# A change to a kernel

A Trainium2 kernel in raw Bass. Each change is traced through the code before it is run; then its result is given, and at the end why.

## The inputs

From the reference program:

~~~python
kernel_name = 'mk_xattn_ffn_d2_seqx_r4_0e161b'
~~~

The reference program's inputs, by name, type and shape:

~~~text
x: float32 [16, 128, 256]
ctx_1024: float32 [16, 128, 256]
mask_Bx1x1xS2_ik0: int32 [16, 1, 1, 128]
L0_xattn_Wq: float32 [256, 256]
L0_xattn_bq: float32 [256]
L0_xattn_Wk: float32 [256, 256]
L0_xattn_bk: float32 [256]
L0_xattn_Wv: float32 [256, 256]
L0_xattn_bv: float32 [256]
L0_xattn_gamma: float32 [256]
L0_xattn_beta: float32 [256]
L0_ffn_Wr: float32 [8, 256]
L0_ffn_br: float32 [8]
L0_ffn_Wl1: float32 [8, 256, 1024]
L0_ffn_bl1: float32 [8, 1024]
L0_ffn_Wl2: float32 [8, 512, 256]
L0_ffn_bl2: float32 [8, 256]
L0_ffn_biases_N: float32 [8]
L1_xattn_Wq: float32 [256, 1024]
L1_xattn_Wk: float32 [256, 1024]
L1_xattn_Wv: float32 [256, 1024]
L1_xattn_Wk_ip: float32 [256, 1024]
L1_xattn_Wv_ip: float32 [256, 1024]
L1_xattn_Wk_ap: float32 [256, 1024]
L1_xattn_Wv_ap: float32 [256, 1024]
L1_xattn_Wo: float32 [1024, 256]
L1_xattn_bo: float32 [256]
L1_xattn_rel_k: float32 [33, 64]
L1_xattn_rel_v: float32 [33, 64]
L1_xattn_alpha: float32 []
L1_xattn_beta: float32 []
L1_ffn_w1: float32 [1024, 256]
L1_ffn_conv_w: float32 [1024, 1, 3]
L1_ffn_conv_b: float32 [1024]
L1_ffn_w2: float32 [256, 1024]
~~~

## The kernel

This version passes the check below. Parts that the changes do not touch are left out, as marked.

~~~python
from contextlib import ExitStack
import itertools
import numpy as np
import concourse.bass as bass
from concourse import mybir
F32 = mybir.dt.float32
BF16 = mybir.dt.bfloat16
I32 = mybir.dt.int32
U32 = mybir.dt.uint32
ALU = mybir.AluOpType
ACT = mybir.ActivationFunctionType
X = mybir.AxisListType.X
P = 128
NB = 16
D = 256
# ... lines 16 to 37 left out
        self.eng, self.sem, self.per, self.n, self.base = eng, sem, per, 0, 0
# ... lines 39 to 88 left out
def layer0(nc, t, shared):
    with ExitStack() as ctx:
# ... lines 91 to 104 left out
        def sem(name):
            shared["semaphores"].append(nc.alloc_semaphore(name=name))
            return shared["semaphores"][-1]
# ... lines 108 to 111 left out
        ident, before, ones = cst("ident"), cst("before"), cst("ones")
# ... lines 113 to 128 left out
        x_res = [sb(f"a_xr{p}", [P, D]) for p in range(2)]
# ... lines 130 to 188 left out
        s_res = [sem(f"a_res{p}") for p in range(2)]
        s_x1out = [sem(f"a_x1out{p}") for p in range(2)]
        names = ("keep var rstd xn t_mm t_sb q_mm q_sb k_mm k_sb v_mm v_sb s_mm s_max s_exp p_mm p_sb pv_mm ot_sb ot_mm att var1 rstd1 "
                 "x1 var2 rstd2 xn1 t1_mm t1_sb r_mm score esc pos_mm chosen prefix slot res")
        g = {n: sem("a_" + n) for n in names.split()}
# ... lines 194 to 198 left out
        l_norm, l_out, l_choose, l_list, l_fin = (sem("al_" + n) for n in "norm out choose list final".split())
# ... lines 200 to 225 left out
        def there(b):
            return not isinstance(b, int) or 0 <= b < NB
# ... lines 228 to 247 left out
        def _(sp):
# ... lines 249 to 260 left out
            def load_residual(b, p):
                since(sp, g["x1"], b - 1)
                sp.dma_start(x_res[p][:, :], rows_of(t["x"], b)).then_inc(s_res[p], 16)
                sp.dma_start(c_res[p][:, :], rows_of(t["ctx"], b)).then_inc(s_res[p], 16)
# ... lines 265 to 297 left out
        def _(pool):
# ... lines 299 to 314 left out
            def residual(b, i, p):
                pool.wait_ge(s_res[p], 32 * (i + 1))
                nc.gpsimd.tensor_tensor(c_res[p][:, :], c_res[p][:, :], bv[:, :], ALU.add)
                nc.gpsimd.tensor_tensor(x_res[p][:, :], x_res[p][:, :], beta[:, :], ALU.add).then_inc(g["res"], 1)
# ... lines 319 to 323 left out
            def masks(b, p):
# ... lines 325 to 328 left out
                nc.gpsimd.tensor_scalar(masked[p][:, :], mask_in[p][:, :], 0.0, cst("masked"), ALU.is_equal, ALU.mult)\
# ... lines 330 to 578 left out
        def _(dve):
# ... lines 580 to 594 left out
            def norm_rows(b, p):
                dve.wait_ge(g["rstd"], b + 1)
                since(dve, g["t_mm"], b - 1)
                nc.vector.tensor_scalar(xn[p][:, :], x_in[p][:, :], agg[:, 0, 0:1], rstd[:, 0, 1:2], ALU.subtract, ALU.mult)\
# ... lines 599 to 602 left out
            def keys(b, p):
# ... lines 604 to 606 left out
                for c in range(KD):
                    ins = nc.vector.scalar_tensor_tensor(kT[:, c, :, :], M[1][:, c * P:(c + 1) * P].unsqueeze(1).to_broadcast([P, 2, P]),
                                                         bk[:, c:c + 1], keep[p][:, :, :], ALU.add, ALU.mult)
# ... lines 610 to 622 left out
            def attention_out(done):
                out.wait(done)
                nc.vector.tensor_tensor(att[:, :, :], o[:, :, 0:DH0], den[:, :].unsqueeze(2).to_broadcast([P, NH, DH0]), ALU.mult)\
                    .then_inc(g["att"], 1)
            def out_rows(b, p):
                if isinstance(b, int) and b == 0:
                    dve.wait_ge(s_later, LATER_READY)
                dve.wait_ge(g["res"], b + 1)
# ... lines 631 to 638 left out
            def rows_scaled(b):
                dve.wait_ge(g["rstd1"], b + 1)
                return out.add(nc.vector.scalar_tensor_tensor(attf, attf, agg[:, 1, 0:1], gamma[:, :], ALU.subtract, ALU.mult))
            def rows_out(b, i, p, done):
                since(dve, s_x1out[p], 16 * i)
                out.wait(done)
                nc.vector.scalar_tensor_tensor(x1[p][:, :], attf, rstd[:, 1, 1:2], x_res[p][:, :], ALU.mult, ALU.add)\
# ... lines 646 to 651 left out
            def rows_normal(b, i, p):
                dve.wait_ge(g["rstd2"], b + 1)
                since(dve, s_sc[p], 32 * i)
                nc.vector.tensor_scalar(xn1[p][:, :], x1[p][:, :], agg[:, 2, 0:1], rstd[:, 2, 1:2], ALU.subtract, ALU.mult)\
# ... lines 656 to 686 left out
            def list_rows(b, done):
                place.wait(done)
                return place.add(nc.vector.tensor_tensor(picked_row[:, :, :], hot(b),
                                                         at_row[:, :].unsqueeze(1).to_broadcast([P, TOPK, NE]), ALU.mult))
# ... lines 691 to 759 left out
            fin(nc.vector.tensor_tensor(cmp8[:, :, :], cst("upto").rearrange("p (a b) -> p a b", a=NE),
                                        ntile[:, :].unsqueeze(1).to_broadcast([P, NE, NE]), ALU.mult))
            fin(nc.vector.tensor_reduce(tile_end[:, :], cmp8[:, :, :], X, ALU.add))
            fin(nc.vector.tensor_tensor(tile_start[:, :], tile_end[:, :], ntile[:, :], ALU.subtract))
            fin(nc.vector.scalar_tensor_tensor(shift[:, :], tile_start[:, :], -float(P), cst("list"), ALU.mult, ALU.add))
# ... lines 765 to 772 left out
            fin(nc.vector.tensor_tensor(cmpt[:, :, :], cmpt[:, :, :], shift[:, :].unsqueeze(1).to_broadcast([P, N_TILES, NE]), ALU.mult))
            fin(nc.vector.tensor_reduce(tr[:, :], cmpt[:, :, :], X, ALU.add))
            fin(nc.vector.scalar_tensor_tensor(tr[:, :], tt[:, :], float(P), tr[:, :], ALU.mult, ALU.add))
# ... lines 776 to 782 left out
def experts(nc, t, shared):
    with ExitStack() as ctx:
# ... lines 785 to 788 left out
        def sem(name):
            shared["semaphores"].append(nc.alloc_semaphore(name=name))
            return shared["semaphores"][-1]
# ... lines 792 to 810 left out
        Y = ps("b_Y", [P, D])
# ... lines 812 to 816 left out
        s_out = [sem(f"b_out_{p}") for p in range(2)]
        names = "rt_mm rt_sb g_mm u_mm bias_sb w_gate w_up silu hid y_mm y_sb"
        g = {n: sem("b_" + n) for n in names.split()}
# ... lines 820 to 831 left out
        def there(n):
            return not isinstance(n, int) or 0 <= n < N_TILES
        block = ctx.enter_context(nc.Block())
        @block.sync
        def _(sp):
# ... lines 837 to 841 left out
            def store(n, p):
                sp.wait_ge(g["y_sb"], n + 1)
                sp.dma_start(t["expert_out"][bass.ds(n * P, P)], out[p][:, :]).then_inc(s_out[p], 16)
# ... lines 845 to 860 left out
            sp.wait_ge(s_out[0], 16 * ((N_TILES + 1) // 2))
            sp.wait_ge(s_out[1], 16 * (N_TILES // 2))
# ... lines 863 to 900 left out
        def _(pe):
# ... lines 902 to 925 left out
            def steps(n, i, p):
# ... lines 927 to 935 left out
                for k in range(KH):
                    w = w2[:, bass.ds(e, 1), k, :].rearrange("p o n -> p (o n)")
                    ins = nc.tensor.matmul(Y[:, :], hidT[p][:, k, :], w, start=(k == 0), stop=(k == KH - 1))
                ins.then_inc(g["y_mm"], 1)
            by_tile(steps)(pe)
        @block.vector
        def _(dve):
            dve.wait_ge(shared["s_experts"], shared["experts_ready"])
            def combine():
# ... lines 945 to 948 left out
                lk.add(nc.vector.tensor_tensor(chances.rearrange("p (b k) e -> p b k e", b=NB), onehot[:, :, :, :],
                                               shared["escore"][:, :, :].unsqueeze(2).to_broadcast([P, NB, TOPK, NE]), ALU.mult))
                lk(nc.vector.tensor_tensor(shifts, flat, shared["shift"][:, :].unsqueeze(1).to_broadcast([P, NB * TOPK, NE]), ALU.mult))
# ... lines 952 to 957 left out
                lk(nc.vector.tensor_tensor(weights[:, :, :], val, tot.unsqueeze(2).to_broadcast([P, NB, TOPK]), ALU.mult))
# ... lines 959 to 970 left out
            def hidden(n, p):
                since(dve, g["y_mm"], n - 1)
                dve.wait_ge(g["silu"], n + 1)
                apart(dve, g["u_mm"], n + 1)
                for m in range(KH):
                    ins = nc.vector.scalar_tensor_tensor(hidT[p][:, m, :], U[p][:, m, :], bias[p][:, KH + m:KH + m + 1], gate[p][:, m, :],
                                                         ALU.add, ALU.mult)
# ... lines 978 to 990 left out
            def steps(n, i, p):
# ... lines 992 to 1002 left out
                since(dve, s_out[p], 16 * i)
                apart(dve, g["y_mm"], n + 1)
                nc.vector.tensor_tensor(out[p][:, :], Y[:, :], b2[:, bass.ds(e_out, 1), :].rearrange("p o n -> p (o n)"), ALU.add)\
# ... lines 1006 to 1009 left out
MH = HID // P
# ... lines 1011 to 1067 left out
class Front:
    def __init__(self, nc, t, shared, sb):
        def sem(name):
            shared["semaphores"].append(nc.alloc_semaphore(name=name))
            return shared["semaphores"][-1]
# ... lines 1073 to 1085 left out
        self.l_norm, self.l_in, self.l_pool = (sem("dl_" + n) for n in "norm in pool".split())
        self.g = {n: sem("d_" + n) for n in "var rstd xn inv1 rnd xi xt_mm row1_mm".split()}
# ... lines 1088 to 1090 left out
    def inverse_std(self, pool, b):
# ... lines 1092 to 1097 left out
        nc.gpsimd.tensor_scalar(rstd[:, 2:3], agg[:, 0:1], rstd[:, 1:2], -1.0, ALU.mult, ALU.mult).then_inc(self.g["rstd"], 1)
# ... lines 1099 to 1106 left out
    def rounded(self, act, b):
# ... lines 1108 to 1120 left out
    def units(self, dve, b, p):
# ... lines 1122 to 1126 left out
        lk(nc.vector.tensor_scalar(self.unit1[p][:, :], self.peak1[:, :], FLOOR, 1.0 / LEVELS, ALU.max, ALU.mult))
        since(dve, self.g["rnd"], b)
        nc.vector.reciprocal(self.inv1[:, :], self.unit1[p][:, :]).then_inc(self.g["inv1"], 1)
def attention1(nc, t, shared):
    with ExitStack() as ctx:
# ... lines 1132 to 1135 left out
        def sem(name):
            shared["semaphores"].append(nc.alloc_semaphore(name=name))
            return shared["semaphores"][-1]
# ... lines 1139 to 1232 left out
        names = "filled emptied pick x2 var rstd xn x2b s_mm s_sub s_exp share soft tails bandv pv_mm o_mm o_sb y_mm x3"
        g = {n: sem("c_" + n) for n in names.split()}
        l_front, l_sum, l_pool = (sem("cl_" + n) for n in "front sum pool".split())
# ... lines 1236 to 1241 left out
        def sheared(d, at, step, parts, width):
            part, head, _ = d.ap
            return bass.AP(d.tensor, d.offset + at, [[part[0] + step, parts], [head[0], NH], [1, width]])
# ... lines 1245 to 1254 left out
        def there(b):
            return not isinstance(b, int) or b < NB
# ... lines 1257 to 1348 left out
        def _(pool):
# ... lines 1350 to 1369 left out
            def normalise(b, p, h):
                hs = slice(h * HS, (h + 1) * HS)
                pool.wait_ge(g["share"], 2 * b + h + 1)
                for s, (a, z) in enumerate(STREAMS):
                    ins = nc.gpsimd.tensor_tensor(soft[p][:, hs, a:z], soft[p][:, hs, a:z],
                                                  share[:, s, hs].unsqueeze(2).to_broadcast([P, HS, z - a]), ALU.mult)
                ins.then_inc(g["soft"], 1)
            def tails(b, p):
                pool.wait_ge(g["soft"], 2 * b + 2)
                since(pool, g["bandv"], b)
                nc.gpsimd.tensor_tensor(far[:, :, :], soft[p][:, :, 0:TEXT],
                                        cst("behind_band").unsqueeze(1).to_broadcast([P, NH, TEXT]), ALU.mult).then_inc(g["tails"], 1)
# ... lines 1382 to 1393 left out
            for m in range(MH):
                for k in range(3):
                    nc.gpsimd.tensor_scalar(shared["tap"][:, m, k, :], cst("halves"), taps[:, m, k:k + 1], None, ALU.mult)
# ... lines 1397 to 1413 left out
        def _(act):
# ... lines 1415 to 1429 left out
            def short_keys():
                def step(u, first):
# ... lines 1432 to 1442 left out
                step(0, True)
                with act.Fori(1, MT1 // 2) as u:
                    step(u, False)
# ... lines 1446 to 1475 left out
            def attended(b):
                since(act, g["y_mm"], b)
# ... lines 1478 to 1541 left out
            feed.rounded(act, 0)
            attended(NB - 1)
            feed.normal(act, 1, 1)
            feed.rounded(act, 1)
        @block.tensor
        def _(pe):
# ... lines 1548 to 1648 left out
            def output(b):
# ... lines 1650 to 1653 left out
                ins.then_inc(g["y_mm"], 1)
# ... lines 1655 to 1723 left out
        def _(dve):
# ... lines 1725 to 1727 left out
            def rows(b, i, p):
# ... lines 1729 to 1732 left out
                front(nc.vector.scalar_tensor_tensor(x_in[p][:, :], picked[p][0][:, :], w[0], x_in[p][:, :], ALU.mult, ALU.add))
                since(dve, g["x2b"], b - 1)
                nc.vector.scalar_tensor_tensor(x2[p][:, :], picked[p][1][:, :], w[1], x_in[p][:, :], ALU.mult, ALU.add)\
# ... lines 1736 to 1740 left out
            def rows_normal(b, p):
                dve.wait_ge(g["rstd"], b + 1)
                nc.vector.tensor_scalar(xn[p][:, :], x2[p][:, :], agg[p][:, 0:1], rstd[p][:, 1:2], ALU.subtract, ALU.mult)\
# ... lines 1744 to 1770 left out
            def shares(b, p, h):
# ... lines 1772 to 1779 left out
                nc.vector.tensor_tensor(share[:, :, hs], share[:, :, hs], coef[:, :, hs], ALU.mult).then_inc(g["share"], 1)
# ... lines 1781 to 1784 left out
            def output(b, i, p):
                dve.wait_ge(g["y_mm"], b + 1)
# ... lines 1787 to 1800 left out
            nc.vector.tensor_tensor(steps_v[:, :], steps_v[:, :], first_row[:, :], ALU.subtract).then_inc(s_steps, 1)
            nc.vector.tensor_copy(first_v[:, :], relT["v"][:, 0:1].to_broadcast([P, P])).then_inc(s_steps, 1)
            dve.wait_ge(s_ffn, 32)
            for k in two:
                nc.vector.tensor_reduce(wsum[:, k:k + 1], wf[k], X, ALU.add, apply_absolute_value=True).then_inc(s_sums, 1)
            dve.wait_ge(s_setup, 1)
            nc.vector.memset(coef[:, 0, :], 1.0).then_inc(s_alpha, 1)
            for s in range(1, NS):
                nc.vector.tensor_scalar(coef[:, s, :], tanhs[:, s - 1:s].to_broadcast([P, NH]), 1.0, None, ALU.add).then_inc(s_alpha, 1)
            dve.wait_ge(s_alpha, NS)
            link = Link(dve, l_ffn, 8)
            dve.wait_ge(s_total, 1)
            link(nc.vector.tensor_scalar(wunit[:, :], O[0][:, 0, 0:2], 1.0 / W_N, FLOOR, ALU.mult, ALU.max))
            link(nc.vector.reciprocal(wscale[:, :], wunit[:, :]))
            for k in two:
                link(nc.vector.tensor_scalar(wf[k], wf[k], wscale[:, k:k + 1], ROUND, ALU.mult, ALU.add))
                link(nc.vector.tensor_scalar(wf[k], wf[k], -ROUND, -1.0, ALU.add, ALU.max))
                link(nc.vector.tensor_scalar(shared["ffn"][k], wf[k], 1.0, None, ALU.min))
            dve.wait_ge(s_fold, 1)
            nc.vector.tensor_tensor(bo[:, :], S[:, HS:HS + KD, :].rearrange("p k n -> p (k n)"), bo[:, :], ALU.add).then_inc(s_folded, 1)
            def steps(b, i, p, first, last):
                less_max(b, i, p, 0)
                if back(b - 2):
                    output(b - 2, i - 1, p)
                if there(b + 2):
                    rows(b + 2, i + 1, p)
                if not first:
                    ends(b - 1, 1 - p)
                if there(b + 2):
                    rows_normal(b + 2, p)
                less_max(b, i, p, 1)
                for h in range(2):
                    shares(b, p, h)
            by_batch(steps)(dve)
            feed.statistics(dve, 0, 0, 0)
            output(NB - 2, NPAIR - 1, 0)
            ends(NB - 1, 1)
            feed.units(dve, 0, 0)
            feed.statistics(dve, 1, 0, 1)
            feed.units(dve, 1, 1)
            output(NB - 1, NPAIR - 1, 1)
def feed_forward(nc, t, shared, out):
    with ExitStack() as ctx:
        def sb(name, shape, dt=F32):
            return ctx.enter_context(nc.sbuf_tensor(name, shape, dt))
        def ps(name, shape, dt=F32):
            return ctx.enter_context(nc.psum_tensor(name, shape, dt))
        def sem(name):
            shared["semaphores"].append(nc.alloc_semaphore(name=name))
            return shared["semaphores"][-1]
        const = shared["const"]
        def cst(name):
            a, z = CONST_AT[name]
            return const[:, a:z]
        ident = cst("ident")
        two = range(2)
        wunit, tap = shared["ffn_unit"], shared["tap"]
        w1, w2 = (w.rearrange("p (k n) -> p k n", k=k) for w, k in zip(shared["ffn"], (KD, MH)))
        ident_b = sb("d_ident", [P, P], BF16)
        cbias = sb("d_cbias", [P, MH])
        front = shared["front"]
        unit1, xi, round_up = front.unit1, front.xi, front.round_up
        x_res = [sb(f"d_xr{p}", [P, D]) for p in two]
        xiT = sb("d_xiT", [P, KD, P], BF16)
        row1 = sb("d_row1", [P, P])
        row2 = sb("d_row2", [P, P])
        hp = [sb(f"d_hp{p}", [P, MH, P + 2]) for p in two]
        act_h = [sb(f"d_act{p}", [P, MH // 2, P, 2]) for p in two]
        whole = sb("d_whole", [P, MH, P])
        top = sb("d_top", [P, P])
        peak2, unit2, inv2 = sb("d_peak2", [P, 1]), sb("d_unit2", [P, 1]), sb("d_inv2", [P, 1])
        gi = sb("d_gi", [P, MH, P], BF16)
        step = [sb(f"d_step{p}", [P, 1]) for p in two]
        res = [sb(f"d_res{p}", [P, D]) for p in two]
        H = ps("d_H", [P, MH, P])
        CV = [ps(f"d_CV{k}", [P, 512]) for k in range(4)]
        Y = ps("d_Y", [P, 512])
        R = ps("d_R", [P, 4, P])
        XT, (R1, R2, TT) = R[:, 0, :].bitcast(BF16), (R[:, k, :] for k in range(1, 4))
        s_w = sem("d_weights")
# ... lines 1881 to 1887 stand in the diff
            return slice(h * MH // 4, (h + 1) * MH // 4), slice(h * MH // 2, (h + 1) * MH // 2)
        s_res = [sem(f"d_res{p}") for p in two]
        s_out = [sem(f"d_out{p}") for p in two]
        names = "xt_sb row1_sb h_mm h cv_mm silu top tt_mm unit2 inv2 row2_mm row2_sb scaled rounded gi step y_mm y_sb y"
        g = {**front.g, **{n: sem("d_" + n) for n in names.split()}}
        def by_batch(steps):
            def run(eng):
                for b in range(-3, 4):
                    steps(b, b // 2, b % 2)
                with eng.Fori(2, NB // 2 - 3) as i:
                    for p in range(2):
                        steps(i * 2 + p, i, p)
                for b in range(NB - 6, NB + 2):
                    steps(b, b // 2, b % 2)
            return run
        def there(b):
            return not isinstance(b, int) or 0 <= b < NB
        def ahead(b):
            return isinstance(b, int) and b in two
        def rows_of(d, b):
            return d[bass.ds(b, 1)].rearrange("o p d -> (o p) d")
        def tiles_of(half):
            return [(half * 2 + u + cross * MH // 2, cross, CV[half * 2 + cross][:, u * P:(u + 1) * P]) for u in two for cross in two]
        block = ctx.enter_context(nc.Block())
        @block.sync
        def _(sp):
            def load_residual(b, p):
# ... lines 1915 to 1921 stand in the diff
            def steps(b, i, p):
                if there(b + 6):
                    front.load(sp, b + 6, p)
                if there(b):
                    load_residual(b, p)
                if there(b - 2):
                    store(b - 2, p)
            by_batch(steps)(sp)
            for p in two:
                sp.wait_ge(s_out[p], 16 * (NB // 2))
        @block.gpsimd
        def _(pool):
            def output_step(b, p):
                apart(pool, g["unit2"], b + 1)
                nc.gpsimd.tensor_scalar(step[p][:, :], unit2[:, :], wunit[:, 1:2], None, ALU.mult).then_inc(g["step"], 1)
            def output(b, i, p):
                pool.wait_ge(g["y_sb"], b + 1)
                pool.wait_ge(s_res[p], 16 * (i + 1))
                nc.gpsimd.tensor_tensor(res[p][:, :], res[p][:, :], x_res[p][:, :], ALU.add).then_inc(g["y"], 1)
            nc.gpsimd.tensor_copy(ident_b[:, :], ident).then_inc(s_id, 1)
            for p in two:
                nc.gpsimd.memset(hp[p][:, :, 0:1], 0.0).then_inc(s_pad, 1)
                nc.gpsimd.memset(hp[p][:, :, P + 1:P + 2], 0.0).then_inc(s_pad, 1)
# ... lines 1945 to 1951 stand in the diff
                if there(b + 5):
                    front.inverse_std(pool, b + 5)
            by_batch(steps)(pool)
        @block.scalar
        def _(act):
            def rows_sb(b):
                act.wait_ge(g["row1_mm"], b + 1)
                since(act, g["h_mm"], b)
                nc.scalar.activation(xiT[:, :, :], XT.rearrange("p (k n) -> p k n", k=KD), ACT.Copy).then_inc(g["xt_sb"], 1)
            def steps_sb(b):
                act.wait_ge(g["row1_mm"], b + 1)
                since(act, g["h"], b)
                nc.scalar.activation(row1[:, :], R1, ACT.Copy, scale=wunit[:, 0:1]).then_inc(g["row1_sb"], 1)
            def activate(b, p, half):
                if isinstance(b, int) and b == 0 and half == 0:
                    act.wait_ge(s_w, 16)
                act.wait_ge(g["cv_mm"], 2 * b + half + 1)
                since(act, g["rounded"], b - 1)
                for m, _, region in tiles_of(half):
                    ins = nc.scalar.activation(act_h[p][:, m // 2, :, m % 2], region, ACT.Silu, bias=cbias[:, m:m + 1])
                ins.then_inc(g["silu"], 1)
            def scales_sb(b):
                act.wait_ge(g["row2_mm"], b + 1)
                since(act, g["scaled"], b)
                nc.scalar.activation(row2[:, :], R2, ACT.Copy).then_inc(g["row2_sb"], 1)
            def last_columns(p):
                for h in two:
                    blocks, columns = parts_of(h)
                    act.wait_ge(last_scaled, h + 1)
                    nc.scalar.activation(whole[:, columns, :].rearrange("p (a u) n -> p a u n", u=2),
                                         act_h[p][:, blocks, :, :].rearrange("p a n u -> p a u n"), ACT.Identity, bias=round_up[:, 0:1]).then_inc(last_rounded, 1)
            def whole_columns(b, p):
                act.wait_ge(g["scaled"], b + 1)
                since(act, g["gi"], b)
                nc.scalar.activation(whole[:, :, :].rearrange("p (a u) n -> p a u n", u=2),
                                     act_h[p][:, :, :, :].rearrange("p a n u -> p a u n"), ACT.Identity, bias=round_up[:, 0:1]).then_inc(g["rounded"], 1)
            def output(b, i, p):
                act.wait_ge(g["y_mm"], b + 1)
                since(act, s_out[p], 16 * i)
                act.wait_ge(g["step"], b + 1)
                nc.scalar.activation(res[p][:, :], Y[:, 0:D], ACT.Copy, scale=step[p][:, 0:1]).then_inc(g["y_sb"], 1)
            def steps(b, i, p):
                if there(b - 1):
                    scales_sb(b - 1)
                if there(b + 2):
                    rows_sb(b + 2)
# ... lines 1998 to 2004 stand in the diff
                    last_columns(1 - p)
                elif there(b - 1):
                    whole_columns(b - 1, 1 - p)
                if there(b + 1):
                    activate(b + 1, 1 - p, 0)
                if there(b + 4) and not ahead(b + 4):
                    front.normal(act, b + 4, p)
                if there(b + 1):
                    activate(b + 1, 1 - p, 1)
            by_batch(steps)(act)
        @block.tensor
        def _(pe):
            pe.wait_ge(s_id, 1)
            def transposes(b, p):
                pe.wait_ge(g["xi"], b + 1)
                if there(b - 3):
                    pe.wait_ge(g["unit2"], b - 2)
                else:
                    since(pe, g["row1_sb"], b)
                for c in range(KD):
                    ins = nc.tensor.transpose(XT[:, c * P:(c + 1) * P], xi[p][:, c * P:(c + 1) * P], ident_b[:, :])
                ins.then_inc(g["xt_mm"], 1)
                nc.tensor.matmul(R1, unit1[p][:, 0:1].to_broadcast([P, P]), ident, start=True, stop=True).then_inc(g["row1_mm"], 1)
            def hidden(b):
                pe.wait_ge(g["xt_sb"], b + 1)
                since(pe, g["h"], b)
                for m in range(MH):
                    for c in range(KD):
                        ins = nc.tensor.matmul(H[:, m, :], w1[:, c, m * P:(m + 1) * P], xiT[:, c, :], start=(c == 0), stop=(c == KD - 1))
                ins.then_inc(g["h_mm"], 1)
            def convolve(b, p, half):
                if half == 0:
                    pe.wait_ge(g["h"], b + 1)
                apart(pe, g["silu"], 2 * (b - 1) + half + 1)
                tiles = tiles_of(half)
                for u, k in itertools.product(two, range(3)):
                    for m, cross, region in tiles[2 * u:2 * u + 2]:
                        for a in two:
                            r, c = a * HALF, (a ^ cross) * HALF
                            ins = nc.tensor.matmul(region[c:c + HALF, :], tap[r:r + HALF, m, k, :], hp[p][r:r + HALF, m, k:k + P],
                                                   start=(k == 0), stop=(k == 2), tile_position=(r, c))
                ins.then_inc(g["cv_mm"], 1)
            def highest(b):
                pe.wait_ge(g["top"], b + 1)
                if there(b + 2):
                    pe.wait_ge(g["row1_sb"], b + 3)
                else:
                    pe.wait_ge(g["row2_sb"], b)
                nc.tensor.transpose(TT, top[:, :], ident).then_inc(g["tt_mm"], 1)
            def scales(b):
                pe.wait_ge(g["inv2"], b + 1)
                nc.tensor.matmul(R2, inv2[:, 0:1].to_broadcast([P, P]), ident, start=True, stop=True).then_inc(g["row2_mm"], 1)
            def output(b):
                if not final(b):
                    pe.wait_ge(g["gi"], b + 1)
                since(pe, g["y_sb"], b)
                for m in range(MH):
                    if final(b) and m % (MH // 2) == 0:
                        pe.wait_ge(last_gi, 1 + m // (MH // 2))
                    ins = nc.tensor.matmul(Y[:, 0:D], gi[:, m, :], w2[:, m, :], start=(m == 0), stop=(m == MH - 1))
                ins.then_inc(g["y_mm"], 1)
            def steps(b, i, p):
                if there(b + 1):
                    convolve(b + 1, 1 - p, 0)
                if there(b + 2):
                    hidden(b + 2)
                if there(b):
                    highest(b)
                if there(b + 1):
                    convolve(b + 1, 1 - p, 1)
                if there(b + 3):
                    transposes(b + 3, 1 - p)
                if there(b):
                    scales(b)
                if there(b - 1):
                    output(b - 1)
            by_batch(steps)(pe)
        @block.vector
        def _(dve):
            out_l = Link(dve, l_out, 1)
            def hidden(b, p):
                dve.wait_ge(g["h_mm"], b + 1)
                dve.wait_ge(g["row1_sb"], b + 1)
                since(dve, g["cv_mm"], 2 * (b - 1))
                nc.vector.tensor_tensor(hp[p][:, :, 1:P + 1], H[:, :, :], row1[:, :].unsqueeze(1).to_broadcast([P, MH, P]), ALU.mult)\
                    .then_inc(g["h"], 1)
            def highest(b, p):
                dve.wait_ge(g["silu"], 2 * b + 2)
                since(dve, g["tt_mm"], b)
                nc.vector.tensor_reduce(top[:, :], act_h[p][:, :, :, :].rearrange("p a n u -> p n a u"), mybir.AxisListType.XY, ALU.max, apply_absolute_value=True)\
                    .then_inc(g["top"], 1)
            def scales(b, p):
                out_l.begin(b)
                dve.wait_ge(g["tt_mm"], b + 1)
                out_l(nc.vector.tensor_reduce(peak2[:, :], TT, X, ALU.max))
                since(dve, g["step"], b)
                nc.vector.tensor_scalar(unit2[:, :], peak2[:, :], FLOOR, 1.0 / LEVELS, ALU.max, ALU.mult).then_inc(g["unit2"], 1)
                dve.wait_ge(g["unit2"], b + 1)
                since(dve, g["row2_mm"], b)
                nc.vector.reciprocal(inv2[:, :], unit2[:, :]).then_inc(g["inv2"], 1)
            def scaled(b, p):
                dve.wait_ge(g["row2_sb"], b + 1)
                nc.vector.tensor_tensor(act_h[p][:, :, :, :], act_h[p][:, :, :, :],
                                        row2[:, :].unsqueeze(1).unsqueeze(3).to_broadcast([P, MH // 2, P, 2]), ALU.mult)\
                    .then_inc(g["scaled"], 1)
            def last_scales(p):
                dve.wait_ge(g["row2_sb"], NB)
                for h in two:
                    blocks, _ = parts_of(h)
                    nc.vector.tensor_tensor(act_h[p][:, blocks, :, :], act_h[p][:, blocks, :, :],
                                            row2[:, :].unsqueeze(1).unsqueeze(3).to_broadcast([P, MH // 4, P, 2]), ALU.mult)\
                        .then_inc(last_scaled, 1)
            def last_columns():
                dve.wait_ge(g["y_mm"], NB - 1)
                for h in two:
                    _, columns = parts_of(h)
                    dve.wait_ge(last_rounded, h + 1)
                    nc.vector.tensor_scalar(gi[:, columns, :], whole[:, columns, :], -ROUND, LEVELS, ALU.add, ALU.min).then_inc(last_gi, 1)
            def whole_columns(b, p):
                dve.wait_ge(g["rounded"], b + 1)
                since(dve, g["y_mm"], b)
# ... lines 2126 to 2136 stand in the diff
                if there(b):
                    scales(b, p)
                if final(b - 1):
                    last_columns()
                elif there(b - 1):
                    whole_columns(b - 1, 1 - p)
                if there(b + 5):
                    front.statistics(dve, b + 5, i + 2 + p, 1 - p)
# ... lines 2145 to 2150 stand in the diff
def release_semaphores(nc, shared):
    nc.clear_and_free_semaphores(shared["semaphores"])
    nc.all_engine_barrier()
    shared["semaphores"] = []
def build(nc, t, out, phases="ABC"):
    with ExitStack() as ctx:
        def sb(name, shape, dt=F32):
            return ctx.enter_context(nc.sbuf_tensor(name, shape, dt))
        shared = {
            "const": sb("const", [P, CONST_W]),
            "mhalf": sb("mhalf", [P, 1]),
            "onehot": sb("onehot", [P, NB, TOPK, NE]),
            "escore": sb("escore", [P, NB, NE]),
            "shift": sb("shift", [P, NE]),
            "slots": sb("slots", [P, NB, TOPK]),
            "weights": sb("weights", [P, NB, TOPK]),
            "tile_rows": sb("tile_rows", [P, NB, TOPK], I32),
            "tile_expert": sb("tile_expert", [P, N_TILES], I32),
            "tile_row": sb("tile_row", [P, N_TILES], I32),
            "semaphores": [],
            "s_experts": ctx.enter_context(nc.semaphore("s_experts")),
            "s_layer1": ctx.enter_context(nc.semaphore("s_layer1")),
            "s_short": ctx.enter_context(nc.semaphore("s_short")),
            "short": sb("short_context", [P, KD * NB * NSHORT]),
            "s_text_out": [ctx.enter_context(nc.semaphore(f"s_text_out{k}")) for k in range(TEXT_BANKS)],
            "early": sb("early", [P, len(L1_EARLY) * KD * INNER + NE * D]),
        }
        size = KD * INNER
        shared["layer1"] = weights = {}
        for n, name in enumerate(L1_EARLY):
            weights[name] = shared["early"][:, n * size:(n + 1) * size].rearrange("p (k n) -> p k n", n=INNER)
        def load_layer1(eng, part):
            n = len(L1_EARLY) * size // LAYER1_PARTS
            eng.dma_start(shared["early"][:, bass.ds(part * n, n)], t["L1_early"][:, bass.ds(part * n, n)]).then_inc(shared["s_layer1"], 16)
        shared["load_layer1"] = load_layer1
        shared["b2"] = shared["early"][:, len(L1_EARLY) * size:].rearrange("p (e d) -> p e d", e=NE)
        t["lists"] = nc.dram_tensor("expert_lists", (NE * ROWS_E, D), F32, kind="Internal").ap()
        t["expert_out"] = nc.dram_tensor("expert_out", (N_TILES * P, D), F32, kind="Internal").ap()
        t["x1"] = nc.dram_tensor("rows_after_attention", (NB, P, D), F32, kind="Internal").ap()
        t["x3"] = nc.dram_tensor("rows_after_attention_1", (NB, P, D), F32, kind="Internal").ap()
        t["values"] = [nc.dram_tensor(f"values{s}", (NB * n, INNER), F32, kind="Internal").ap() for s, n in enumerate(ROWS_OF)]
        t["prob_rows"] = [nc.dram_tensor(f"prob_rows{p}", (P, NH, BANDW), F32, kind="Internal").ap() for p in range(2)]
        with ExitStack() as moe:
            for name, shape in (("w1", [P, NE, KD, 2 * HE]), ("w2", [P, NE, KH, D]), ("b1", [P, NE, 2 * KH])):
                shared[name] = moe.enter_context(nc.sbuf_tensor("moe_" + name, shape, F32))
            def load_experts(eng, e, half):
                s = shared["s_experts"]
                def one(a):
                    return a[bass.ds(e, 1)]
                rows = slice(half * P, (half + 1) * P)
                eng.dma_start(shared["w1"][:, bass.ds(e, 1), half, :], one(t["L0_Wl1"])[:, rows].rearrange("e p n -> p e n")).then_inc(s, 16)
                ks = slice(half * KH // 2, (half + 1) * KH // 2)
                eng.dma_start(shared["w2"][:, bass.ds(e, 1), ks, :].rearrange("p o k n -> p (o k) n"),
                              one(t["L0_Wl2"])[:, half * HE // 2:(half + 1) * HE // 2].rearrange("e (k p) n -> p (e k) n", p=P)).then_inc(s, 16)
            shared["experts_ready"] = 16 * 4 * NE
            shared["load_experts"] = load_experts
            layer0(nc, t, shared)
            release_semaphores(nc, shared)
            experts(nc, t, shared)
        shared["ffn"] = [sb(f"ffn_w{k}", [P, W_N // P], BF16)[:, :] for k in range(2)]
        shared["tap"] = sb("ffn_tap", [P, MH, 3, HALF])
        shared["ffn_unit"] = sb("ffn_unit", [P, 2])
        shared["front"] = Front(nc, t, shared, sb)
        layer1(nc, t, shared, out)
def transposed_context(a):
    a = a.reshape(-1, KD, P).transpose(2, 1, 0)
    return a.reshape(P, -1)
def crossed_halves(a):
    a = a.reshape(2, MH // 2, 2, HALF, -1)
    return np.stack([a[0], a[1][:, ::-1]]).reshape(HID, -1)
def layout1(L1_xattn_Wq, L1_xattn_Wk, L1_xattn_Wv, L1_xattn_Wk_ip, L1_xattn_Wv_ip, L1_xattn_Wk_ap, L1_xattn_Wv_ap, L1_xattn_Wo,
            L1_xattn_bo, L1_xattn_rel_k, L1_xattn_rel_v, L1_xattn_alpha, L1_xattn_beta, L1_ffn_w1, L1_ffn_conv_w, L1_ffn_conv_b,
            L1_ffn_w2):
    early = {"Wq": L1_xattn_Wq, "Wk0": L1_xattn_Wk, "Wk1": L1_xattn_Wk_ip, "Wk2": L1_xattn_Wk_ap, "Wv0": L1_xattn_Wv, "Wv1": L1_xattn_Wv_ip}
    return {
        "L1_early": np.stack([early[n].reshape(KD, P, INNER) for n in L1_EARLY]).transpose(2, 0, 1, 3).reshape(P, -1),
        "L1_Wv0": L1_xattn_Wv, "L1_Wv2": L1_xattn_Wv_ap, "L1_Wo": L1_xattn_Wo, "L1_bo": L1_xattn_bo,
        "L1_relk": np.concatenate([L1_xattn_rel_k.T] * 2), "L1_relv": np.concatenate([L1_xattn_rel_v.T] * 2),
        "L1_relv_rows": np.concatenate([L1_xattn_rel_v[1:]] * BH), "L1_relv_first": L1_xattn_rel_v[0],
        "L1_alphas": np.stack([L1_xattn_alpha, L1_xattn_beta]),
# ... lines 2231 to 2262 left out
~~~

## The check

Each version is built for the chip and then run in the instruction-level simulator with its race detector on. The run must end, and the outputs must be finite and agree with the reference within bounds. A version can fail by a data race, a semaphore race, a deadlock, NaN or inf, wrong values, a read of memory that it has not written, or a refusal by the build. The simulator fills memory that was never written with NaN and refuses most reads of bytes that still belong to an earlier tile.

## Change 1, to the kernel above

~~~diff
--- before.py
+++ after.py
@@ -1881,7 +1881,7 @@
         s_pad = sem("d_pad")
         s_id = sem("d_id")
         l_out = sem("dl_out")
-        last_scaled, last_rounded, last_gi = (sem("d_last_" + n) for n in "scaled rounded gi".split())
+        last_scaled, last_rounded, last_gi, last_y = (sem("d_last_" + n) for n in "scaled rounded gi y".split())
         def final(b):
             return isinstance(b, int) and b == NB - 1
         def parts_of(h):
@@ -1915,7 +1915,10 @@
                 since(sp, g["y"], b - 1)
                 sp.dma_start(x_res[p][:, :], rows_of(t["x3"], b)).then_inc(s_res[p], 16)
             def store(b, p):
-                sp.wait_ge(g["y"], b + 1)
+                if final(b):
+                    sp.wait_ge(last_y, 1)
+                else:
+                    sp.wait_ge(g["y"], b + 1)
                 sp.dma_start(rows_of(out, b), res[p][:, :]).then_inc(s_out[p], 16)
             front.load(sp, 2, 0)
             sp.dma_start(cbias[:, :], t["L1_conv_b"]).then_inc(s_w, 16)
@@ -1945,7 +1948,7 @@
             def steps(b, i, p):
                 if there(b + 3) and not ahead(b + 3):
                     front.whole_rows(pool, b + 3, 1 - p)
-                if there(b - 2):
+                if there(b - 2) and not final(b - 2):
                     output(b - 2, i - 1, p)
                 if there(b):
                     output_step(b, p)
@@ -1998,7 +2001,7 @@
                     steps_sb(b + 2)
                 if there(b + 3) and not ahead(b + 3):
                     front.rounded(act, b + 3)
-                if there(b - 2):
+                if there(b - 2) and not final(b - 2):
                     output(b - 2, i - 1, p)
                 if final(b - 1):
                     act.wait_ge(g["gi"], b - 1)
@@ -2126,11 +2129,13 @@
                 nc.vector.tensor_scalar(gi[:, :, :], whole[:, :, :], -ROUND, LEVELS, ALU.add, ALU.min).then_inc(g["gi"], 1)
             dve.wait_ge(s_pad, 4)
             def steps(b, i, p):
+                if final(b):
+                    highest(b, p)
                 if final(b - 1):
                     last_scales(1 - p)
                 elif there(b - 1):
                     scaled(b - 1, 1 - p)
-                if there(b):
+                if there(b) and not final(b):
                     highest(b, p)
                 if there(b + 2):
                     hidden(b + 2, p)
@@ -2145,6 +2150,11 @@
                 if there(b + 4) and not ahead(b + 4):
                     front.units(dve, b + 4, p)
             by_batch(steps)(dve)
+            dve.wait_ge(g["y_mm"], NB)
+            dve.wait_ge(g["step"], NB)
+            dve.wait_ge(s_res[1], 16 * NB // 2)
+            dve.wait_ge(s_out[1], 16 * (NB // 2 - 1))
+            nc.vector.scalar_tensor_tensor(res[1][:, :], Y[:, 0:D], step[1][:, 0:1], x_res[1][:, :], ALU.mult, ALU.add).then_inc(last_y, 1)
 def layer1(nc, t, shared, out):
     attention1(nc, t, shared)
     feed_forward(nc, t, shared, out)
~~~

### Trace

1. The diff, hunk by hunk.
 - A new semaphore `last_y` (`d_last_y`), made by the same generator as the other three.
 - `store` on sync: batch 15 waits on `last_y >= 1` in place of `g["y"] >= 16`; it reads `res[1]`.
 - Pool `steps`: `output(15)` is dropped (read `res[1]` and `x_res[1]`, incremented `y`).
 - Scalar `steps`: `output(15)` is dropped (read `Y` and `step[1]`, wrote `res[1]`, incremented `y_sb`).
 - Vector `steps`: at b = 15, `highest(15)` moves ahead of `scaled(14)`; it touches `act_h[1]`, `top`, `silu`, `tt_mm`.
 - Vector tail: four waits, then one `scalar_tensor_tensor` from `Y`, `step[1]`, `x_res[1]` into `res[1]`, incrementing `last_y`.

2. Names and trips. The generator now yields four names from "scaled rounded gi y" to four targets. `sem` is called inside it, so `last_y` is on the `shared["semaphores"]` list. `"d_last_y"` does not repeat `"d_y"`. `by_batch` with NB = 16 runs b = -3..3, the loop i = 2..4 (b = 4..9), then b = 10..17. `final(b)` is true only for the integer 15, so in the loop the symbolic b gives False and the old branches are emitted. The count of semaphores rises by one; the total cannot be formed from the printed lines.

3. Store of batch 15. At b = 17, p = 1, `store(15, 1)` emits `sp.wait_ge(last_y, 1)`. The only increment of `last_y` is the new vector instruction. `s_out[1]` counts stores 1, 3, ..., 15, eight of them, and the final wait is `16 * (NB // 2)` = 128. Does the SP queue hold something the vector tail needs behind this store? The last residual load is issued at b = 15 and store 14 at b = 16, both earlier. The count closes.

4. Who else needed the dropped increments? `y` now ends at 15 and `y_sb` at 15. Waits on `y`: `load_residual` wants b - 1, at most 14; `store(14)` wants 15. Waits on `y_sb`: PE `output(15)` has `since(pe, g["y_sb"], b)` with 15, met by scalar `output(14)` at scalar step 16; pool `output(14)` wants 15. Nothing printed asks either for 16.

5. The waits that went with the dropped instructions were, for batch 15: `y_mm >= 16`, `since(act, s_out[1], 16 * 7)` (b = 17 gives i - 1 = 7), `step >= 16`, and on pool `y_sb >= 16`, `s_res[1] >= 16 * 8`. The tail has `y_mm` NB = 16, `step` NB = 16, `s_res[1]` at `16 * NB // 2` = 128, and `s_out[1]` at 16 * 7 = 112. All four figures match; the `y_sb` wait has no use any more, as one instruction does both halves.

6. Can the new write to `res[1]` meet an older access? Its last users are batch 13: scalar wrote it, pool added in place and raised `y` to 14, SP waited for that and stored it. `s_out[1] >= 112` needs seven odd stores of 16 each; the eighth is behind `last_y`, so it cannot fill the count. The chain scalar, pool, DMA, vector is complete, and the Trainium skill's DMA page says the full increment means the data has landed.

7. `x_res[1]`: loads for 1, 3, ..., 15 give 128 only when the load of 15 is complete, and no later load follows. `step[1]`: pool `output_step(15)` at pool step 15 is the sixteenth increment and the last. Its write over batch 13's value follows pool `output(13)`, issued earlier in that same step after `y_sb >= 14`, so the scalar read is over.

8. `Y`: is the bank free of other engines when vector reads it? `Y` is `[P, 512]` fp32, a full 2 KiB bank. PE `output(15)` is the last writer and its final matmul raises `y_mm` to 16; scalar's last read of `Y` was batch 14, before the PE wrote (step 4). No `output(16)` exists. The bank is quiet.

9. Legality of the new operand list. One PSUM tensor (`Y`), one SBUF tensor, a `[P, 1]` SBUF scalar, fp32 SBUF output; the Trainium skill's PSUM page allows at most one PSUM tensor input on VectorE. Both SBUF operands start at partition 0. The value is Y * step + x_res, what Copy with scale followed by the add produced. None of its inputs is written by vector itself, so no same-engine read-after-write arises.

10. The moved `highest(15)`: does its `silu >= 32` depend on `scaled(14)`, now behind it? `silu` 32 comes from `activate(15, 1, 1)` at scalar step 14. Its waits: `cv_mm >= 32` from PE step 14, and `rounded >= 14` from `whole_columns(13)` earlier in scalar step 14, which needs `scaled(13)` at vector step 14. PE `convolve(15, 0)` needs `h >= 16`, from vector `hidden(15)` at step 13. Half 1 stands behind PE `highest(14)`, which needs `top >= 15` (vector step 14) and `row2_sb >= 14` (scalar step 14, first item). None of it reaches vector step 15. `tt_mm >= 15` is PE `highest(14)` too. No cycle.

11. Memory in the moved call: it reads `act_h[1]`, written by the `activate` just awaited, while `scaled(14)` works on `act_h[0]`. `top` is rewritten only after `tt_mm >= 15`. PE `highest(15)` may now arrive sooner and write `TT`, in the bank of `R2`, which scalar reads in `scales_sb(14)`. Is that a bank conflict? PE `highest(15)` takes the else branch, `row2_sb >= 15`, raised by exactly that read. Vector's earlier read of `TT` in `scales(14)` precedes `inv2` 15, which PE `scales(14)` awaited.

12. Does the tail hang? `y_mm` 16 needs `last_gi` 1 and 2, from vector `last_columns` at step 16, ahead of the tail. That needs `last_rounded` from scalar step 16, which needs `last_scaled` from vector step 16, issued before `last_columns`, and `gi >= 15` from vector step 15. Scalar `output(14)`, ahead of it, needs `y_mm >= 15` from PE and `s_out[0]` 112, from store 12. All close.

13. Forecast: no fault found. The riskiest new access is the vector write of `res[1]` after batch 13's store, closed by `dve.wait_ge(s_out[1], 16 * (NB // 2 - 1))`; the shared `R` bank under the earlier `highest(15)` is closed by `pe.wait_ge(g["row2_sb"], b)`. The version should pass.

Verdict before the run: it passes the check (chance of passing: 93 in 100).

### Result

The version passed the check. It also gave the right result on a Trainium2 chip.

## Why change 1 passed

A near version failed with a semaphore race:

~~~text
SemaphoreRace: DVE (I-11564) increments semaphore 231:d_y from 15 to 16 and is not ordered after SP (I-9381)'s wait for it >= 15, which can be met by Pool (I-9586) (incremented it to 15) and also by this update: on hardware the wait may pass after either.
~~~

From that version to this one:

~~~diff
--- before.py
+++ after.py
@@ -1882,5 +1882,5 @@
         s_id = sem("d_id")
         l_out = sem("dl_out")
-        last_scaled, last_rounded, last_gi = (sem("d_last_" + n) for n in "scaled rounded gi".split())
+        last_scaled, last_rounded, last_gi, last_y = (sem("d_last_" + n) for n in "scaled rounded gi y".split())
         def final(b):
             return isinstance(b, int) and b == NB - 1
@@ -1916,5 +1916,8 @@
                 sp.dma_start(x_res[p][:, :], rows_of(t["x3"], b)).then_inc(s_res[p], 16)
             def store(b, p):
-                sp.wait_ge(g["y"], b + 1)
+                if final(b):
+                    sp.wait_ge(last_y, 1)
+                else:
+                    sp.wait_ge(g["y"], b + 1)
                 sp.dma_start(rows_of(out, b), res[p][:, :]).then_inc(s_out[p], 16)
             front.load(sp, 2, 0)
@@ -2152,5 +2155,5 @@
             dve.wait_ge(s_res[1], 16 * NB // 2)
             dve.wait_ge(s_out[1], 16 * (NB // 2 - 1))
-            nc.vector.scalar_tensor_tensor(res[1][:, :], Y[:, 0:D], step[1][:, 0:1], x_res[1][:, :], ALU.mult, ALU.add).then_inc(g["y"], 1)
+            nc.vector.scalar_tensor_tensor(res[1][:, :], Y[:, 0:D], step[1][:, 0:1], x_res[1][:, :], ALU.mult, ALU.add).then_inc(last_y, 1)
 def layer1(nc, t, shared, out):
     attention1(nc, t, shared)
~~~

The easiest place to break was the signal for the last store. The final `res[1]` is now written by the vector engine, while `y` is incremented by Pool in `output` for every earlier batch. In the near version the vector instruction ended in `.then_inc(g["y"], 1)`, and `store` waited on `g["y"]` for every batch.

The message names the pair: the DVE update takes `d_y` from 15 to 16, and SP's wait for 15, which is `store(14)` by `sp.wait_ge(g["y"], b + 1)`, can be met by Pool's increment or by this one. The tail's waits are on `y_mm`, `step`, `s_res[1]` and `s_out[1]`. The last of these, 112, covers store 13 and says nothing of SP passing the wait for store 14. So nothing orders the vector increment after that wait, or after Pool's increment to 15.

The rule behind the message: an increment that could also meet an earlier wait must be ordered after that wait, or after the increments that the wait counts. In this version the instruction ends in `.then_inc(last_y, 1)`, and `store` takes `sp.wait_ge(last_y, 1)` when `final(b)`. `y` then has Pool as its only printed incrementer, ending at 15, and `last_y` has one increment and one wait.

The trace in hindsight. The forecast was right. Steps 3 and 4 decided it: one increment of `last_y`, and `y` ending at 15 with `store(14)` its last wait. Neither step asked whether two engines incrementing `y` would have raced, which is the fault of the near version.

The pass settles in the simulator the doubts on `res[1]` reuse (step 6), the `R` bank (step 11) and the tail hang (step 12).

Recounted: `s_res[1]` 128, `s_out[1]` 112, `silu` 32, `cv_mm` 32 and `top` 15 hold.

Step 13 ranked the `res[1]` write riskiest; the near run points to the store's semaphore.

To carry over. When the last trip's work moves to another engine, check whether its increment lands on a semaphore that the old engine still raises, and whether, for every earlier wait that it could also meet, it is ordered after that wait or after the increments that the wait counts; a semaphore of its own closes this.
